# Earlier start and deeper PSUM buffering for operand selection in the exact recurrent products

A Trainium2 kernel in raw Bass, reviewed for correctness before it was run.

## The reference

~~~python
import numpy as np
import jax
import jax.numpy as jnp
def _softmax(x, axis=-1):
    return jax.nn.softmax(x, axis=axis)
def _gelu(x):
    return jax.nn.gelu(x, approximate=True)
def _silu(x):
    return jax.nn.silu(x)
def _sigmoid(x):
    return jax.nn.sigmoid(x)
def _layernorm(x, axis=-1, eps=1e-05):
    m = jnp.mean(x, axis=axis, keepdims=True)
    v = jnp.var(x, axis=axis, keepdims=True)
    return (x - m) / jnp.sqrt(v + eps)
def _scatter_add(tgt, idx, src, axis=0):
    return tgt.at[idx].add(src)
def _segment_sum(src, seg, n):
    return jax.ops.segment_sum(src, seg, n)
kernel_name = 'mk_adaln_ffn_d1_seqx_r4_020e3a'
def setup_inputs(seed: int=0):
    np.random.seed(seed)
    _w = jnp.asarray
    def _rec_inputs():
        import jax
        import jax.numpy as jnp
        _rk = jax.random.key(seed)
        x = -1.394e-06 + 0.9999 * jax.random.normal(jax.random.fold_in(_rk, 1), (64, 64, 512), jnp.float32)
        _lenS = 64 - jax.random.randint(jax.random.fold_in(_rk, 7), (64,), 0, max(1, 64 // 4) + 1, jnp.int32)
        _lenS2 = 64 - jax.random.randint(jax.random.fold_in(_rk, 8), (64,), 0, max(1, 64 // 4) + 1, jnp.int32)
        cond_2048 = -0.00499425 + 1.0058 * jax.random.normal(jax.random.fold_in(_rk, 11), (64, 512), jnp.float32)
        return (x, cond_2048)
    x, cond_2048 = _rec_inputs()
    def _L0_cond_setup():
        import jax, jax.numpy as jnp
        import numpy as np
        B, T, D = (16, 128, 512)
        key = jax.random.key(seed)
        k0, k1, k2, k3 = jax.random.split(key, 4)
        scale = 1.0 / np.sqrt(D)
        return {'initial_state': jax.random.normal(k0, (B, D), jnp.float32), 'inputs': jax.random.normal(k1, (B, T, D), jnp.float32), 'W_ih': jax.random.normal(k2, (D, 3 * D), jnp.float32) * scale, 'W_hh': jax.random.normal(k3, (D, 3 * D), jnp.float32) * scale, 'b_ih': jnp.zeros((3 * D,), jnp.float32), 'b_hh': jnp.zeros((3 * D,), jnp.float32)}
    _L0_cond_all = _L0_cond_setup()
    _L0_cond_in = {k: v for k, v in _L0_cond_all.items() if k in ('W_ih', 'W_hh', 'b_ih', 'b_hh')}
    del _L0_cond_all
    def _L0_ffn_setup():
        import jax, jax.numpy as jnp
        import numpy as np
        FP8_MAX = 448.0
        GLOBAL_DIV = 448.0 * 6.0
        def _fp8(x):
            return x.astype(jnp.float8_e4m3fn).astype(jnp.float32)
        def _reorder_quantize_x(x, idx):
            scale = jnp.max(jnp.abs(x)) / GLOBAL_DIV
            xr = (x / scale)[:, idx]
            scale_x = jnp.max(jnp.abs(xr), axis=1, keepdims=True) / FP8_MAX
            qx = _fp8(xr / scale_x)
            return (qx, scale_x, scale)
        def _qlinear(qx, scale_x, scale, W, idx, out_idx=None):
            Wr = W[:, idx]
            w_scale = jnp.max(jnp.abs(Wr), axis=1, keepdims=True) / FP8_MAX
            qw = _fp8(Wr / w_scale)
            y = qx * scale_x @ (qw * w_scale).T * scale
            if out_idx is not None:
                y = y[:, out_idx]
            return y
        key = jax.random.key(seed)
        ks = jax.random.split(key, 6)
        B, S, H, I = (2, 256, 512, 1408)
        return {'x': jax.random.normal(ks[0], (B, S, H), jnp.float32), 'w_gate': jax.random.normal(ks[1], (I, H), jnp.float32) * 0.02, 'w_up': jax.random.normal(ks[2], (I, H), jnp.float32) * 0.02, 'w_down': jax.random.normal(ks[3], (H, I), jnp.float32) * 0.02, 'up_reorder_index': jax.random.permutation(ks[4], jnp.arange(H, dtype=jnp.int64)), 'down_reorder_index': jax.random.permutation(ks[5], jnp.arange(I, dtype=jnp.int64))}
    _L0_ffn_all = _L0_ffn_setup()
    _L0_ffn_in = {k: v for k, v in _L0_ffn_all.items() if k in ('w_gate', 'w_up', 'w_down', 'up_reorder_index', 'down_reorder_index')}
    del _L0_ffn_all
    return {'x': x, 'cond_2048': cond_2048, 'L0_cond_W_ih': _L0_cond_in['W_ih'], 'L0_cond_W_hh': _L0_cond_in['W_hh'], 'L0_cond_b_ih': _L0_cond_in['b_ih'], 'L0_cond_b_hh': _L0_cond_in['b_hh'], 'L0_ffn_w_gate': _L0_ffn_in['w_gate'], 'L0_ffn_w_up': _L0_ffn_in['w_up'], 'L0_ffn_w_down': _L0_ffn_in['w_down'], 'L0_ffn_up_reorder_index': _L0_ffn_in['up_reorder_index'], 'L0_ffn_down_reorder_index': _L0_ffn_in['down_reorder_index']}
def reference(x, cond_2048, L0_cond_W_ih, L0_cond_W_hh, L0_cond_b_ih, L0_cond_b_hh, L0_ffn_w_gate, L0_ffn_w_up, L0_ffn_w_down, L0_ffn_up_reorder_index, L0_ffn_down_reorder_index):
    import jax
    import jax.numpy as jnp
    def _L0_cond_ref(initial_state, inputs, W_ih, W_hh, b_ih, b_hh):
        import jax, jax.numpy as jnp
        import numpy as np
        B, T, D = (16, 128, 512)
        def cell(h, x):
            gi = x @ W_ih + b_ih
            gh = h @ W_hh + b_hh
            i_r, i_z, i_n = jnp.split(gi, 3, axis=-1)
            h_r, h_z, h_n = jnp.split(gh, 3, axis=-1)
            r = jax.nn.sigmoid(i_r + h_r)
            z = jax.nn.sigmoid(i_z + h_z)
            n = jnp.tanh(i_n + r * h_n)
            h_new = (1.0 - z) * n + z * h
            return (h_new, h_new)
        xs = jnp.swapaxes(inputs, 0, 1)
        _, hs = jax.lax.scan(cell, initial_state, xs)
        return jnp.swapaxes(hs, 0, 1)
    def _L0_ffn_ref(x, w_gate, w_up, w_down, up_reorder_index, down_reorder_index):
        import jax, jax.numpy as jnp
        import numpy as np
        FP8_MAX = 448.0
        GLOBAL_DIV = 448.0 * 6.0
        def _fp8(x):
            return x.astype(jnp.float8_e4m3fn).astype(jnp.float32)
        def _reorder_quantize_x(x, idx):
            scale = jnp.max(jnp.abs(x)) / GLOBAL_DIV
            xr = (x / scale)[:, idx]
            scale_x = jnp.max(jnp.abs(xr), axis=1, keepdims=True) / FP8_MAX
            qx = _fp8(xr / scale_x)
            return (qx, scale_x, scale)
        def _qlinear(qx, scale_x, scale, W, idx, out_idx=None):
            Wr = W[:, idx]
            w_scale = jnp.max(jnp.abs(Wr), axis=1, keepdims=True) / FP8_MAX
            qw = _fp8(Wr / w_scale)
            y = qx * scale_x @ (qw * w_scale).T * scale
            if out_idx is not None:
                y = y[:, out_idx]
            return y
        B, S, H = x.shape
        xf = x.reshape(B * S, H)
        qx, sx, sc = _reorder_quantize_x(xf, up_reorder_index)
        g = _qlinear(qx, sx, sc, w_gate, up_reorder_index, out_idx=down_reorder_index)
        u = _qlinear(qx, sx, sc, w_up, up_reorder_index, out_idx=down_reorder_index)
        t = jax.nn.silu(g) * u
        qt, st, sct = _reorder_quantize_x(t, down_reorder_index)
        y = _qlinear(qt, st, sct, w_down, down_reorder_index)
        return y.reshape(B, S, H)
    x = x + _L0_ffn_ref(_L0_cond_ref(cond_2048, x, L0_cond_W_ih, L0_cond_W_hh, L0_cond_b_ih, L0_cond_b_hh), L0_ffn_w_gate, L0_ffn_w_up, L0_ffn_w_down, L0_ffn_up_reorder_index, L0_ffn_down_reorder_index)
    return x
_drawn_inputs = setup_inputs
def setup_inputs(seed=0):
    import zlib
    import numpy as np
    out = dict(_drawn_inputs(seed))
    spreads = {'L0_cond_b_ih': (0.0, 0.8), 'L0_cond_b_hh': (0.0, 0.8)}
    factors = {'cond_2048': 8.0,
     'L0_cond_W_ih': 3.775,
     'L0_cond_W_hh': 7.742,
     'L0_ffn_w_gate': 3.531,
     'L0_ffn_w_up': 3.677,
     'L0_ffn_w_down': 3.524}
    for name, (base, spread) in spreads.items():
        noise = np.random.default_rng([zlib.crc32(name.encode()), seed]).standard_normal(out[name].shape)
        drawn = base * np.exp(spread * noise) if base else spread * noise
        out[name] = jnp.asarray(drawn.astype(out[name].dtype))
    for name, factor in factors.items():
        out[name] = (out[name] * factor).astype(out[name].dtype)
    return out
~~~

## The kernel before

This version passed the check below.

Parts that the change does not touch are left out, as marked.

~~~python
import struct
from contextlib import ExitStack
import concourse.bass as bass
from concourse import mybir
ALU = mybir.AluOpType
ACT = mybir.ActivationFunctionType
AX = mybir.AxisListType.X
F32 = mybir.dt.float32
BF16 = mybir.dt.bfloat16
F16 = mybir.dt.float16
I16 = mybir.dt.int16
I32 = mybir.dt.int32
P = 128
FP8_MAX = 448.0
FP8_MIN_NORMAL_EXP = -6
GRID_SHIFT = 20
GRID = float(2 ** GRID_SHIFT)
GRID_FLOOR = 1.5 * 2.0 ** (FP8_MIN_NORMAL_EXP + GRID_SHIFT)
EXP_MASK = 0x7F80
HALF_BIT = 0x0040
COUNT_SCALE = 1.0 / 16
EXACT = 8
X_FINE, H_FINE = 2, 4
X_SUMS = 4
PRODUCTS = ((0, 0), (0, 1), (1, 0), (1, 1), (2, 0), (2, 1), (3, 0), (3, 1), (4, 1), (5, 1), (6, 1), (7, 1))
CUT_FROM = 5
PIECE_TOP = 2.0 ** 10
PEAK_MIN = 2.0 ** -60
ROUND = 1.5 * 2.0 ** 23
COARSE = 2.0 ** 5
GRID_UP = ROUND * COARSE
GRID_ONE = ROUND
GRID_DOWN = ROUND / COARSE
EXP32_MASK = 0x7F800000
HIGH12_MASK = -4096
BK = 16
BUFS = 4
PAIR = 2
SK = 8
W3, WX, W1, W2, W0, W00 = range(6)
W_KINDS = 6
A0, A1, A2, A1H, A3, A2H = range(6)
A_KINDS = 6
LOW_ROWS = (A0, A1, A0, A0, A2, A2, A1H, A3)
LOW_LOADS = ((0, W3, 5), (5, W1, 3))
WHOLE_ROWS = (A0, A1)
WHOLE_LOAD = (W0, 2)
SUM_ROWS = (A1H, A2H, A0, A0, A1H, A0, A1H, A0)
SUM_LOADS = ((0, W2, 2), (2, W3, 6))
HIGH_ONE = 2.0 ** 15
SOLO = 3
EXP_LO, EXP_HI = -87.80000305175781, 88.72
LOG2E, LN2_HI, LN2_LO = 1.4426950216293335, 0.693359375, -0.00021219444170128554
EXP_POLY = (0.00019875691214110702, 0.001398199936375022, 0.008333452045917511, 0.04166579619050026, 0.1666666567325592, 0.5)
TANH_MAX = 7.998811721801758
TANH_NUM = (-2.7607683663038313e-16, 2.0001879384549948e-13, -8.604671836165423e-11, 5.122297253024044e-08, 1.4857223504805006e-05, 0.0006372619536705315, 0.004893524572253227)
TANH_DEN = (1.1982583600911312e-06, 0.00011853470641653985, 0.0022684347350150347, 0.0048935250379145145)
TANH_SMALL = 0.0003999999607913196
EL_OPS = 204
WEAVE = 10
TEMPS = 24
# ... lines 62 to 66 left out
FIRST_PARTS = {first: halves(first) for first in (TANH_NUM[0], TANH_DEN[0])}
def need(eng, semaphore, value):
    if not isinstance(value, int) or value > 0:
        eng.wait_ge(semaphore, value)
def build(nc, x, cond, w_ih, w_hh, b_ih, b_hh, w_gate, w_up, w_down, up_idx, dn_idx, out):
    B, T, D = x.shape
    I = w_gate.shape[0]
    G3 = 3 * D
    KD = D // P
    KI = I // P
    HALF = D // 2
    NT = T * B // P
    NPAIR = T // 2
    BODY = 4
    CH = [(o, min(512, I - o)) for o in range(0, I, 512)]
    assert B == 64 and D == 512 and I % P == 0 and T % BODY == 0 and len(CH) == 3
    WS = COUNT_SCALE ** -1 / FP8_MAX ** 2
    ctx = ExitStack()
    with ctx:
        def sb(name, shape, dt=F32):
            return ctx.enter_context(nc.sbuf_tensor(name, shape, dt))
        def sem(name):
            return ctx.enter_context(nc.semaphore(name))
        psum = ctx.enter_context(nc.psum_tensor("psum", [P, 8, 512], F32))
        all_states = nc.dram_tensor("all_states", [T, B, D], F32, kind="Internal").ap()
        NBK = D // BK
        SUBS = BK // SK
        UC = G3 // 2 // 2
        OPERANDS = 4
        PB = P // BK
        Q = 32
        WHOLE_KINDS = len(WHOLE_ROWS)
        LOW_SEL = B - SK
        WHOLE_SEL = (WHOLE_KINDS - 1) * SK
        with ExitStack() as ex:
            def esb(name, shape, dt=F32):
                return ex.enter_context(nc.sbuf_tensor(name, shape, dt))
            ex_ident = esb("ex_ident", [P, P])
            w_rows = nc.dram_tensor("w_rows", [2 * NBK, SUBS * W_KINDS * SK, G3], F16, kind="Internal").ap()
# ... lines 106 to 116 left out
            PLAIN = EXACT - X_SUMS
            gates_plain = esb("gates_plain", [P, PLAIN, 2 * UC])
            with ExitStack() as sx:
                def ssb(name, shape, dt=F32):
                    return sx.enter_context(nc.sbuf_tensor(name, shape, dt))
                def ssem(name):
                    return sx.enter_context(nc.semaphore(name))
                CHUNKS = 2 * KD
# ... lines 125 to 164 left out
                SCALE_LINKS = 7
                with nc.Block() as block:
                    def write_rows(eng, n, sub):
                        for q in range(PB):
                            at = q * BK + sub * SK
# ... lines 170 to 189 left out
                    @block.gpsimd
                    def _(pool):
                        nc.gpsimd.memset(ex_ident[:], 0.0).then_inc(id_z, 1)
                        pool.wait_ge(id_z, 1)
                        nc.gpsimd.affine_select(out=ex_ident[:], in_=ex_ident[:], compare_op=ALU.not_equal, fill=1.0,
                                                base=0, pattern=[[-1, P]], channel_multiplier=1).then_inc(id_ok, 1)
# ... lines 196 to 218 left out
                    def _(v):
# ... lines 220 to 263 left out
                        for c in range(CHUNKS):
                            v.wait_ge(raw_in[c], 16)
                            nc.vector.tensor_reduce(mxs[:, c:c + 1], raw[:, c, :], AX, ALU.max, apply_absolute_value=True).then_inc(max_done, 1)
                        nc.vector.memset(peaks[:], 0.0).then_inc(pks, 1)
                        v.wait_ge(pks, 1)
                        v.wait_ge(x_max_in, 32)
                        nc.vector.tensor_reduce(peaks[0:B, 2:3], x_flat[0:B, 0:EXACT * D], AX, ALU.max, apply_absolute_value=True).then_inc(pks, 1)
                        nc.vector.tensor_reduce(peaks[B:2 * B, 3:4], x_flat[B:2 * B, 0:D], AX, ALU.max, apply_absolute_value=True).then_inc(pks, 1)
                        v.wait_ge(max_done, CHUNKS)
                        for m in range(2):
# ... lines 274 to 310 left out
                    def _(pe):
                        pe.wait_ge(id_ok, 1)
                        pe.wait_ge(pks, 6)
                        nc.tensor.transpose(ps_k[0:OPERANDS, 0:P], peaks[:], ex_ident[:]).then_inc(peak_turned, 1)
                        pe.wait_ge(spread_ok, 1)
                        nc.tensor.matmul(ps_k[:, P:P + OPERANDS], ones4[:], spread[:], start=True, stop=True).then_inc(spread_mm, 1)
                        pe.wait_ge(x_max_in, 32)
                        for j in range(2):
# ... lines 319 to 335 left out
            with ExitStack() as sx:
                def ssb(name, shape, dt=F32):
                    return sx.enter_context(nc.sbuf_tensor(name, shape, dt))
                def ssem(name):
                    return sx.enter_context(nc.semaphore(name))
# ... lines 341 to 358 left out
                selected = [ssem("selected_x"), ssem("selected_h")]
                placed = [ssem("placed_x"), ssem("placed_h")]
                placed_second = ssem("placed_second")
                w_in = [ssem(f"w_in{b}") for b in range(BUFS)]
                whole_in = [ssem(f"whole_in{b}") for b in range(PAIR)]
                whole_ok = ssem("whole_ok")
                hot_ok = ssem("hot_ok")
                run_ok = [ssem("run_ok0"), ssem("run_ok1")]
                base_v = [ssem("base_v0"), ssem("base_v1")]
                base_a = [ssem("base_a0"), ssem("base_a1")]
                gates_ok = [ssem("gates_x"), ssem("gates_h")]
                el = ssem("elementwise")
                state_ok = ssem("state_ok")
                state_out = ssem("state_out")
                run = [[psum[:, 2 * m + u, 0:UC] for u in range(2)] for m in range(2)]
                SEL_BANKS = (6, 7)
                ps_a = [[psum[:, SEL_BANKS[m], (2 + j) * P:(3 + j) * P] for j in range(2)] for m in range(2)]
                ps_a_both = [psum[:, SEL_BANKS[m], 2 * P:4 * P] for m in range(2)]
                AHEAD = (0, BUFS)
                LOADED = 16 * 4
                WHOLE_LOADED = 16 * 2 * SUBS * 2
                def fine(i):
                    t, m = PRODUCTS[i]
                    return t < (X_FINE, H_FINE)[m]
                def fine_no(i):
                    return sum(fine(n) for n in range(i))
                def places(i):
                    return 2 * PB if fine(i) else PB
                def placed_by(i):
                    return sum(places(n) for n in range(i) if PRODUCTS[n][1] == PRODUCTS[i][1])
                def second_by(i):
                    return sum(places(n) for n in range(i))
                def block_no(i, c):
                    return i * NBK + c
                def bufs(i):
                    return PAIR if fine(i) else BUFS
                def loaded_before(i, buf):
                    return sum(NBK // bufs(n) * LOADED for n in range(i) if buf < bufs(n))
                def emptied(i, c):
                    return block_no(i, c) + BUFS - bufs(i) + 1
                def blocks(eng, i, block):
                    with eng.Fori(0, NBK // bufs(i)) as n:
                        for b in range(bufs(i)):
                            block(n * bufs(i) + b, b)
                def renewals(eng, renew):
                    with eng.Fori(0, NBK // PAIR - 1) as n:
                        for b in range(PAIR):
                            renew(n * PAIR + (b + 1), (b + 1) % PAIR)
                    renew(NBK - 1, (NBK - 1) % PAIR)
                with nc.Block() as block:
                    @block.sync
                    def _(sp):
                        def load_x(t):
                            for half in range(2):
                                sp.dma_start(a_in[half * B:(half + 1) * B, 0, :],
                                             x[:, t:t + 1, half * HALF:(half + 1) * HALF].rearrange("b t d -> b (t d)")).then_inc(x_in, 16)
                        load_x(0)
# ... lines 416 to 443 left out
                        for i, (t, m) in enumerate(PRODUCTS):
                            if m == 1 and t + 1 < X_SUMS:
                                sp.wait_ge(turned[0], t + 1)
                                load_x(t + 1)
                            weights(i)
                            if m == 1 and t > 0:
                                store_state(t - 1)
                        store_state(EXACT - 1)
                        sp.wait_ge(state_out, 32 * EXACT)
                        sp.wait_ge(x_in, 32 * X_SUMS)
                    @block.gpsimd
                    def _(pool):
                        nc.gpsimd.memset(low_hot[:, 0, 0, 0:1], 0.0).then_inc(hot_ok, 1)
                        def one_hots(i):
                            m = PRODUCTS[i][1]
                            def make(c, buf):
                                pool.wait_ge(placed[m], placed_by(i) + places(i))
                                pool.wait_ge(placed_second, second_by(i) + places(i))
                                pool.wait_ge(hot_ok, block_no(i, c) + 1)
                                pool.wait_ge(run_ok[1], emptied(i, c))
                                if fine(i):
                                    nc.gpsimd.tensor_tensor(
                                        whole_hot[:, buf].rearrange("p s k c -> p (s k) c"),
                                        whole_a[:, bass.ds(c, 1), :].to_broadcast([P, 2 * BK, B]),
                                        whole_mask[:].rearrange("p s k -> p (s k)").unsqueeze(2).to_broadcast([P, 2 * BK, B]),
                                        ALU.mult).then_inc(whole_ok, 1)
                                    pool.wait_ge(whole_ok, block_no(fine_no(i), c) + 1)
                                nc.gpsimd.tensor_tensor(
                                    low_hot[:, buf].rearrange("p (s k) b -> p s k b", s=SUBS),
                                    low_a[:, bass.ds(c, 1), :, :].rearrange("p a s b -> p (a s) b").unsqueeze(2).to_broadcast([P, SUBS, SK, B]),
                                    sum_mask[:].unsqueeze(1).unsqueeze(3).to_broadcast([P, SUBS, SK, B]),
                                    ALU.mult).then_inc(hot_ok, 1)
                            blocks(pool, i, make)
                        for i, (t, m) in enumerate(PRODUCTS):
                            if m == 1 or t < X_FINE:
                                one_hots(i)
                    def picked(n, rows):
                        return psum[rows, SEL_BANKS[n % 2], 0:KD * B].rearrange("p (g b) -> p g b", b=B)
                    def pick_of(i, n):
                        return (n // 2, n % 2) if fine(i) else (n, 0)
                    @block.scalar
                    def _(a):
                        for part in range(2):
                            own = slice(part * B, part * B + Q)
                            for bq in range(2):
                                nc.scalar.activation(whole_a[own, :, bq * Q:(bq + 1) * Q], ex_ident[own, own].unsqueeze(1).to_broadcast([Q, NBK, Q]),
                                                     ACT.Copy, scale=HIGH_ONE)
                        def place(i):
                            m = PRODUCTS[i][1]
                            for n in range(places(i)):
                                a.wait_ge(selected[m], placed_by(i) + n + 1)
                                group, whole = pick_of(i, n)
                                if whole:
                                    last = nc.scalar.activation(whole_a[Q:2 * Q, group::PB, :], picked(n, slice(Q, 2 * Q)), ACT.Copy)
                                else:
                                    for part in range(2):
                                        last = nc.scalar.activation(low_a[part * B:(part + 1) * B, group::PB, 0, :], picked(n, slice(0, B)), ACT.Copy)
                                last.then_inc(placed[m], 1)
                        def bases(i):
                            m = PRODUCTS[i][1]
# ... lines 504 to 516 left out
                        def x_one_hots(i):
                            def make(c, buf):
                                a.wait_ge(placed_second, second_by(i) + places(i))
                                a.wait_ge(hot_ok, block_no(i, c) + 1)
                                a.wait_ge(run_ok[1], emptied(i, c))
# ... lines 522 to 527 left out
                        for i, (t, m) in enumerate(PRODUCTS):
# ... lines 529 to 531 left out
                            elif m == 0:
                                a.wait_ge(placed[0], placed_by(i) + places(i))
                                x_one_hots(i)
                    @block.tensor
                    def _(pe):
                        def cols(half, u):
                            return slice((u * 2 + half) * UC, (u * 2 + half + 1) * UC)
                        nc.tensor.matmul(psum[:, 7, 0:UC], zeros[:], zero_row[:], start=True, stop=True).then_inc(run_ok[1], BUFS)
                        def fine_chain(i):
                            m, fine_count = PRODUCTS[i][1], fine_no(i)
                            rows = [slice(u * B, (u + 1) * B) for u in range(2)]
                            def add_whole(u, buf, sign, kk):
                                for j in range(4):
                                    last = nc.tensor.matmul(run[m][u][j * Q:(j + 1) * Q, :], whole_hot[rows[u], buf, sign, kk, j % 2 * Q:(j % 2 + 1) * Q],
                                                            whole_w[rows[u], buf, j // 2, j % 2, :],
                                                            start=False, stop=True, skip_group_check=True)
                                return last
                            def add_low(u, buf, kk):
                                for j in range(4):
                                    at = (kk // SK * 2 + j // 2) * UC
                                    nc.tensor.matmul(run[m][u][j * Q:(j + 1) * Q, :], low_hot[rows[u], buf, kk, j % 2 * Q:(j % 2 + 1) * Q],
                                                     low_w[rows[u], buf, at:at + UC],
                                                     start=False, stop=True, skip_group_check=True)
                            for u in range(2):
                                for j in range(4):
                                    nc.tensor.matmul(run[m][u][j * Q:(j + 1) * Q, :], zeros[:, 0:Q], zero_row[:], start=True, stop=True, skip_group_check=True)
                            def term(kk, u, more=()):
                                pairs = ((kk, u), *more)
                                for k, side in pairs:
                                    add_whole(side, k // BK, 1, k % BK)
                                for k, side in pairs:
                                    add_low(side, k // BK, k % BK)
                                for k, side in pairs:
                                    last = add_whole(side, k // BK, 0, k % BK)
                                    if k % BK == BK - 1:
                                        last.then_inc(run_ok[side], 1)
                            first_base = block_no(fine_count, 0) + 1
                            def based(u, ready):
                                pe.wait_ge(base_v[u], first_base)
                                pe.wait_ge(base_v[u], ready)
                                pe.wait_ge(base_a[u], ready)
                            with pe.Fori(0, NBK // PAIR) as n:
                                for buf in range(PAIR):
                                    c = n * PAIR + buf
                                    first = buf * BK
                                    ready = (block_no(fine_count, c) + 1)
                                    w_ready = (n * LOADED + (loaded_before(i, buf) + LOADED))
                                    whole_ready = (n * WHOLE_LOADED + (fine_count * (NBK // PAIR) + 1) * WHOLE_LOADED)
                                    hot_ready = (block_no(i, c) + 2)
                                    for value in (ready, w_ready, whole_ready, hot_ready):
                                        pe.compute_val(value)
                                    based(0, ready)
                                    pe.wait_ge(w_in[buf], w_ready)
                                    pe.wait_ge(whole_in[buf], whole_ready)
                                    pe.wait_ge(hot_ok, hot_ready)
                                    for kk in range(SOLO):
                                        term(first + kk, 0)
                                    based(1, ready)
                                    for kk in range(SOLO, BK):
                                        term(first + kk, 0, ((first + kk - SOLO, 1),))
                                    for kk in range(BK - SOLO, BK):
                                        term(first + kk, 1)
                        def sum_chain(i):
                            m = PRODUCTS[i][1]
                            for u in range(2):
                                for half in range(2):
                                    nc.tensor.matmul(run[m][u][half * B:(half + 1) * B, :], zeros[:, 0:B], zero_row[:], start=True, stop=True, skip_group_check=True)
                            with pe.Fori(0, NBK // BUFS) as n:
                                for buf in range(BUFS):
                                    w_ready = n * LOADED + (loaded_before(i, buf) + LOADED)
                                    hot_ready = block_no(i, n * BUFS + buf) + 2
                                    for value in (w_ready, hot_ready):
                                        pe.compute_val(value)
                                    pe.wait_ge(hot_ok, block_no(i, 0) + 2)
                                    pe.wait_ge(w_in[buf], w_ready)
                                    pe.wait_ge(hot_ok, hot_ready)
                                    for kk in range(BK):
                                        for u in range(2):
                                            for half in range(2):
                                                own = slice(u * B, (u + 1) * B)
                                                at = (kk // SK * 2 + half) * UC
                                                last = nc.tensor.matmul(run[m][u][half * B:(half + 1) * B, :], low_hot[own, buf, kk, :], low_w[own, buf, at:at + UC],
                                                                        start=False, stop=True, skip_group_check=True)
                                            if kk == BK - 1:
                                                last.then_inc(run_ok[u], 1)
                        def turn(t, m):
                            if m == 0:
                                pe.wait_ge(x_in, 32 * (t + 1))
                            else:
                                pe.wait_ge(h0_in, 32)
                                need(pe, state_ok, t)
                            need(pe, a_split_ok[m], t)
                            for j in range(2):
                                last = nc.tensor.transpose(ps_a[m][j], a_in[:, m, j * P:(j + 1) * P], ex_ident[:])
                            last.then_inc(turned[m], 1)
                        def pick(i):
                            t, m = PRODUCTS[i]
                            pe.wait_ge(a_split_ok[m], t + 1)
                            need(pe, gates_ok[m], t * 2)
                            for n in range(places(i)):
                                group, whole = pick_of(i, n)
                                if whole:
                                    shift, kinds, pick_rows = WHOLE_SEL, WHOLE_ROWS, whole_sel[:, group]
                                else:
                                    shift, kinds, pick_rows = LOW_SEL, LOW_ROWS if fine(i) else SUM_ROWS, low_sel[:, group]
                                if n >= 2:
                                    pe.wait_ge(placed[m], placed_by(i) + n - 1)
                                    pe.wait_ge(placed_second, second_by(i) + n - 1)
                                for row, kind in enumerate(kinds):
                                    last = nc.tensor.matmul(psum[:, SEL_BANKS[n % 2], 0:KD * B], pick_rows[:, shift - row * SK:shift - row * SK + P],
                                                            a_split[:, kind, m * KD:(m + 1) * KD].rearrange("p g b -> p (g b)"),
                                                            start=row == 0, stop=row == len(kinds) - 1)
                                last.then_inc(selected[m], 1)
                            pe.wait_ge(placed[m], placed_by(i) + places(i))
                            pe.wait_ge(placed_second, second_by(i) + places(i))
                        turn(0, 0)
                        for i, (t, m) in enumerate(PRODUCTS):
                            if m == 1 and t > 0:
                                turn(t, 1)
                            pick(i)
                            if i == 0:
                                turn(0, 1)
                            elif m == 1 and t + 1 < X_SUMS:
                                turn(t + 1, 0)
                            if fine(i):
                                fine_chain(i)
                            else:
                                sum_chain(i)
                    @block.vector
                    def _(v):
                        vt, vs = nc.vector.tensor_tensor, nc.vector.tensor_scalar
                        CUTS = 10
# ... lines 664 to 687 left out
                        def place_second(i):
                            m = PRODUCTS[i][1]
                            for n in range(places(i)):
                                v.wait_ge(selected[m], placed_by(i) + n + 1)
                                group, whole = pick_of(i, n)
                                if whole:
                                    last = nc.vector.tensor_copy(whole_a[B + Q:2 * B, group::PB, :], picked(n, slice(B + Q, 2 * B)))
                                else:
                                    for part in range(2):
                                        last = nc.vector.tensor_copy(low_a[part * B:(part + 1) * B, group::PB, 1, :], picked(n, slice(B, 2 * B)))
                                last.then_inc(placed_second, 1)
                        def first_bases():
                            for u in range(2):
# ... lines 701 to 721 left out
                        def gate_values(i):
                            m = PRODUCTS[i][1]
                            for u in range(2):
                                v.wait_ge(run_ok[u], block_no(i, NBK) + AHEAD[u])
                                nc.vector.scalar_tensor_tensor(by_half((gates_x, gates_h)[m][:])[:, u], run[m][u].rearrange("p (g c) -> p g c", g=3), unscale[:, m:m + 1],
                                                               by_half(bias[:, m, :])[:, u], ALU.mult, ALU.add).then_inc(gates_ok[m], 1)
                        def alternate(one, other):
                            live = [one, other]
# ... lines 730 to 735 left out
                        def elementwise(t):
# ... lines 737 to 745 left out
                            tt, ts, stt = nc.vector.tensor_tensor, nc.vector.tensor_scalar, nc.vector.scalar_tensor_tensor
                            v.wait_ge(gates_ok[0], 2 * min(t + 1, X_SUMS))
                            v.wait_ge(gates_ok[1], 2 * (t + 1))
                            gi, gh = gates_x[:] if t < X_SUMS else gates_plain[:, t - X_SUMS, :], gates_h[:]
                            NS = slice(2 * HALF, 3 * HALF)
                            T_ = [tmp[:, j, :] for j in range(TEMPS)]
# ... lines 752 to 828 left out
                            def fma(dst, a, a_n, b, bh, bl, c, temps, name, done=None):
# ... lines 830 to 854 left out
                                yield
                            def fma_number(dst, first, b, bh, bl, c, temps, name):
                                ah, al, p_, s_, u_, v_ = temps
                                first_h, first_l = FIRST_PARTS[first]
# ... lines 859 to 1011 left out
        NCOL = 2 * KI + KD
# ... lines 1013 to 1016 left out
        row_scratch = nc.dram_tensor("row_scratch", [KD + KI + NCOL, P], F32, kind="Internal").ap()
        with ExitStack() as sx:
            def ssb(name, shape, dt=F32):
                return sx.enter_context(nc.sbuf_tensor(name, shape, dt))
            def ssem(name):
                return sx.enter_context(nc.semaphore(name))
# ... lines 1023 to 1065 left out
            with nc.Block() as block:
# ... lines 1067 to 1093 left out
                @block.gpsimd
                def _(pool):
                    nc.gpsimd.memset(ident[:], 0.0).then_inc(ident_z, 1)
                    pool.wait_ge(ident_z, 1)
                    nc.gpsimd.affine_select(out=ident[:], in_=ident[:], compare_op=ALU.not_equal, fill=1.0,
                                            base=0, pattern=[[-1, P]], channel_multiplier=1).then_inc(ident_ok, 1)
                    nc.gpsimd.iota(colno_i[:], pattern=[[P, KI]], base=0, channel_multiplier=1).then_inc(colno_ok, 1)
                    pool.wait_ge(dcol_in, 16)
                    for m, w in enumerate((w_gate, w_up)):
                        for c in range(KI):
# ... lines 1104 to 1109 left out
                def _(v):
# ... lines 1111 to 1133 left out
                    def quantise_head(raw, mask, cols, scale_col, m, done, before):
                        need(v, q_ok, before)
                        nc.vector.tensor_tensor(masked[:, cols], raw, mask, ALU.mult).then_inc(masked_ok, 1)
                        v.wait_ge(masked_ok, done + 1)
                        nc.vector.tensor_reduce(wmx[:, m:m + 1], masked[:, cols], AX, ALU.max, apply_absolute_value=True).then_inc(wmx_ok, 1)
                        v.wait_ge(wmx_ok, done + 1)
                        nc.vector.tensor_scalar(scale_col, wmx[:, m:m + 1], WS, None, ALU.mult).then_inc(wscale_ok, 1)
# ... lines 1141 to 1176 left out
                def _(a):
                    def values(cols, m, done):
                        a.wait_ge(max_ok, 2 * (done + 1))
                        nc.scalar.activation(val[:, cols], masked[:, cols], ACT.Copy, scale=wsc[:, m, 0:1]).then_inc(val_ok, 1)
                        nc.scalar.activation(vb[:, cols], masked[:, cols], ACT.Copy, scale=wsc[:, m, 1:2]).then_inc(val_ok, 1)
                    def copy_out(dst, first, blocks, bank, done):
                        a.wait_ge(qt_ok, done + 1)
                        for b in range(blocks):
# ... lines 1185 to 1203 left out
                def _(pe):
                    pe.wait_ge(ident16_ok, 1)
                    pe.wait_ge(cnt_ok, 1)
                    nc.tensor.transpose(psT[0:KD + KI, 0:P], used[:], ident[:]).then_inc(cols_t, 1)
                    def turn(o, w, bank):
                        for b in range(w // P):
# ... lines 1210 to 1226 left out
                    pe.wait_ge(trow_ok, 1)
                    nc.tensor.transpose(psT[0:NCOL, 0:P], wcol[:], ident[:]).then_inc(cols_t, 1)
        with ExitStack() as sx:
            def ssb(name, shape, dt=F32):
                return sx.enter_context(nc.sbuf_tensor(name, shape, dt))
            def ssem(name):
                return sx.enter_context(nc.semaphore(name))
# ... lines 1234 to 1329 left out
            FIRST_TURN = 8
            ROUNDS = (T - EXACT) // BODY
            PAIRS = BODY // 2
            def all_rounds(eng, work):
                work(0, False)
                work(1, False)
# ... lines 1336 to 1350 left out
            with nc.Block() as block:
# ... lines 1352 to 1410 left out
                def _(pe):
# ... lines 1412 to 1458 left out
                    def turn_t_first(t):
                        pe.wait_ge(tq_ok, t + 1)
                        pe.wait_ge(qhT_ok, min(t + 3, NT) if isinstance(t, int) else t + 3)
                        for b in range(FIRST_TURN):
                            last = nc.tensor.transpose(ps_q[:, b * P:(b + 1) * P], q[:, b * P:(b + 1) * P], ident16[:])
# ... lines 1464 to 1630 left out
                @block.gpsimd
                def _(pool):
                    def times_up(t, c):
                        o, w = CH[c]
                        s = slice(o, o + w)
                        pool.wait_ge(silu_ok, 3 * t + c + 1)
                        pool.wait_ge(gu_ok, 3 * t + c + 1)
                        need(pool, tval_ok, 2 * t)
                        nc.gpsimd.tensor_tensor(t_t[:, s], u_t[:, s], silu_t[:, s], ALU.mult).then_inc(t_ok, 1)
                    def add_residual(t):
                        pool.wait_ge(ys_ok, t + 1)
                        pool.wait_ge(xres_in, 32 * (t + 1))
                        need(pool, out_w, 32 * t)
                        nc.gpsimd.tensor_tensor(y_t, ys, x_t, ALU.add).then_inc(y_ok, 1)
                    def tile_work(t, buf, loaded):
                        if live(t):
                            times_up(t, 0)
                        if live(t + 2):
                            pool.wait_ge(tile_in[buf], loaded)
                            need(pool, hval_ok, 2 * (t + 2))
                            nc.gpsimd.tensor_tensor(hm, h_tile[buf], up_used, ALU.mult).then_inc(hm_ok, 1)
# ... lines 1652 to 1656 left out
                    for t in range(2):
                        pool.wait_ge(tile_in[t], 16)
                        need(pool, hval_ok, 2 * t)
                        nc.gpsimd.tensor_tensor(hm, h_tile[t], up_used, ALU.mult).then_inc(hm_ok, 1)
# ... lines 1661 to 1668 left out
                def _(v):
                    def state_max(t):
                        v.wait_ge(hm_ok, t + 1)
                        nc.vector.tensor_reduce(hmx[:], hm, AX, ALU.max, apply_absolute_value=True).then_inc(hmx_ok, 1)
                        v.wait_ge(hmx_ok, t + 1)
                        nc.vector.reciprocal(hinv[:], hmx[:]).then_inc(hinv_ok, 1)
# ... lines 1675 to 1716 left out
                    def t_max(t):
                        v.wait_ge(t_ok, 3 * (t + 1))
                        need(v, keep_t, t)
                        nc.vector.tensor_reduce(mx[:], t_t, AX, ALU.max, apply_absolute_value=True).then_inc(tmx_ok, 1)
                        v.wait_ge(tmx_ok, t + 1)
                        nc.vector.reciprocal(inv[:], mx[:]).then_inc(tinv_ok, 1)
# ... lines 1723 to 1790 left out
_INS = ['x', 'cond_2048', 'L0_cond_W_ih', 'L0_cond_W_hh', 'L0_cond_b_ih', 'L0_cond_b_hh', 'L0_ffn_w_gate', 'L0_ffn_w_up',
        'L0_ffn_w_down', 'L0_ffn_up_reorder_index', 'L0_ffn_down_reorder_index']
def kernel(**inputs):
# ... lines 1794 to 1799 left out
    for name in _INS:
        a = _np.ascontiguousarray(inputs[name])
        arrays[f"in_{name}"] = a
        args.append(nc.dram_tensor(f"in_{name}", a.shape, _mybir.dt.from_np(a.dtype), kind="ExternalInput").ap())
    out = nc.dram_tensor("out_y", inputs['x'].shape, F32, kind="ExternalOutput").ap()
# ... lines 1805 to 1807 left out
~~~

## The change

The change overlaps the selection of the split operands with the building of one-hot operands and with the accumulation chains. Selections rotate over four PSUM banks instead of two. GpSimd starts each of the first eight blocks as soon as that block's group has been placed, and TensorE no longer waits for every placement at the end of `pick`. Clearing the running sums becomes one full-height matmul per side, issued ahead of the selections.

~~~diff
--- before.py
+++ after.py
@@ -370,9 +370,11 @@
                 el = ssem("elementwise")
                 state_ok = ssem("state_ok")
                 state_out = ssem("state_out")
                 run = [[psum[:, 2 * m + u, 0:UC] for u in range(2)] for m in range(2)]
-                SEL_BANKS = (6, 7)
+                SEL_BANKS = (6, 7, 4, 5)
+                SELS = len(SEL_BANKS)
+                FIRST = P // BK
                 ps_a = [[psum[:, SEL_BANKS[m], (2 + j) * P:(3 + j) * P] for j in range(2)] for m in range(2)]
                 ps_a_both = [psum[:, SEL_BANKS[m], 2 * P:4 * P] for m in range(2)]
                 AHEAD = (0, BUFS)
                 LOADED = 16 * 4
@@ -395,12 +397,17 @@
                 def loaded_before(i, buf):
                     return sum(NBK // bufs(n) * LOADED for n in range(i) if buf < bufs(n))
                 def emptied(i, c):
                     return block_no(i, c) + BUFS - bufs(i) + 1
-                def blocks(eng, i, block):
-                    with eng.Fori(0, NBK // bufs(i)) as n:
+                def blocks(eng, i, block, first=0):
+                    for c in range(first):
+                        block(c, c % bufs(i))
+                    with eng.Fori(first // bufs(i), NBK // bufs(i)) as n:
                         for b in range(bufs(i)):
                             block(n * bufs(i) + b, b)
+                def placed_for(i, c):
+                    groups = c + 1 if isinstance(c, int) and c < FIRST else FIRST
+                    return groups * (places(i) // FIRST)
                 def renewals(eng, renew):
                     with eng.Fori(0, NBK // PAIR - 1) as n:
                         for b in range(PAIR):
                             renew(n * PAIR + (b + 1), (b + 1) % PAIR)
@@ -456,10 +463,10 @@
                         nc.gpsimd.memset(low_hot[:, 0, 0, 0:1], 0.0).then_inc(hot_ok, 1)
                         def one_hots(i):
                             m = PRODUCTS[i][1]
                             def make(c, buf):
-                                pool.wait_ge(placed[m], placed_by(i) + places(i))
-                                pool.wait_ge(placed_second, second_by(i) + places(i))
+                                pool.wait_ge(placed[m], placed_by(i) + placed_for(i, c))
+                                pool.wait_ge(placed_second, second_by(i) + placed_for(i, c))
                                 pool.wait_ge(hot_ok, block_no(i, c) + 1)
                                 pool.wait_ge(run_ok[1], emptied(i, c))
                                 if fine(i):
                                     nc.gpsimd.tensor_tensor(
@@ -472,14 +479,14 @@
                                     low_hot[:, buf].rearrange("p (s k) b -> p s k b", s=SUBS),
                                     low_a[:, bass.ds(c, 1), :, :].rearrange("p a s b -> p (a s) b").unsqueeze(2).to_broadcast([P, SUBS, SK, B]),
                                     sum_mask[:].unsqueeze(1).unsqueeze(3).to_broadcast([P, SUBS, SK, B]),
                                     ALU.mult).then_inc(hot_ok, 1)
-                            blocks(pool, i, make)
+                            blocks(pool, i, make, FIRST)
                         for i, (t, m) in enumerate(PRODUCTS):
                             if m == 1 or t < X_FINE:
                                 one_hots(i)
                     def picked(n, rows):
-                        return psum[rows, SEL_BANKS[n % 2], 0:KD * B].rearrange("p (g b) -> p g b", b=B)
+                        return psum[rows, SEL_BANKS[n % SELS], 0:KD * B].rearrange("p (g b) -> p g b", b=B)
                     def pick_of(i, n):
                         return (n // 2, n % 2) if fine(i) else (n, 0)
                     @block.scalar
                     def _(a):
@@ -551,11 +558,8 @@
                                     at = (kk // SK * 2 + j // 2) * UC
                                     nc.tensor.matmul(run[m][u][j * Q:(j + 1) * Q, :], low_hot[rows[u], buf, kk, j % 2 * Q:(j % 2 + 1) * Q],
                                                      low_w[rows[u], buf, at:at + UC],
                                                      start=False, stop=True, skip_group_check=True)
-                            for u in range(2):
-                                for j in range(4):
-                                    nc.tensor.matmul(run[m][u][j * Q:(j + 1) * Q, :], zeros[:, 0:Q], zero_row[:], start=True, stop=True, skip_group_check=True)
                             def term(kk, u, more=()):
                                 pairs = ((kk, u), *more)
                                 for k, side in pairs:
                                     add_whole(side, k // BK, 1, k % BK)
@@ -592,11 +596,8 @@
                                     for kk in range(BK - SOLO, BK):
                                         term(first + kk, 1)
                         def sum_chain(i):
                             m = PRODUCTS[i][1]
-                            for u in range(2):
-                                for half in range(2):
-                                    nc.tensor.matmul(run[m][u][half * B:(half + 1) * B, :], zeros[:, 0:B], zero_row[:], start=True, stop=True, skip_group_check=True)
                             with pe.Fori(0, NBK // BUFS) as n:
                                 for buf in range(BUFS):
                                     w_ready = n * LOADED + (loaded_before(i, buf) + LOADED)
                                     hot_ready = block_no(i, n * BUFS + buf) + 2
@@ -625,26 +626,26 @@
                                 last = nc.tensor.transpose(ps_a[m][j], a_in[:, m, j * P:(j + 1) * P], ex_ident[:])
                             last.then_inc(turned[m], 1)
                         def pick(i):
                             t, m = PRODUCTS[i]
+                            need(pe, gates_ok[m], t * 2)
+                            for u in range(2):
+                                nc.tensor.matmul(run[m][u], zeros[:], zero_row[:], start=True, stop=True, skip_group_check=True)
                             pe.wait_ge(a_split_ok[m], t + 1)
-                            need(pe, gates_ok[m], t * 2)
                             for n in range(places(i)):
                                 group, whole = pick_of(i, n)
                                 if whole:
                                     shift, kinds, pick_rows = WHOLE_SEL, WHOLE_ROWS, whole_sel[:, group]
                                 else:
                                     shift, kinds, pick_rows = LOW_SEL, LOW_ROWS if fine(i) else SUM_ROWS, low_sel[:, group]
-                                if n >= 2:
-                                    pe.wait_ge(placed[m], placed_by(i) + n - 1)
-                                    pe.wait_ge(placed_second, second_by(i) + n - 1)
+                                if n >= SELS:
+                                    pe.wait_ge(placed[m], placed_by(i) + n - SELS + 1)
+                                    pe.wait_ge(placed_second, second_by(i) + n - SELS + 1)
                                 for row, kind in enumerate(kinds):
-                                    last = nc.tensor.matmul(psum[:, SEL_BANKS[n % 2], 0:KD * B], pick_rows[:, shift - row * SK:shift - row * SK + P],
+                                    last = nc.tensor.matmul(psum[:, SEL_BANKS[n % SELS], 0:KD * B], pick_rows[:, shift - row * SK:shift - row * SK + P],
                                                             a_split[:, kind, m * KD:(m + 1) * KD].rearrange("p g b -> p (g b)"),
                                                             start=row == 0, stop=row == len(kinds) - 1)
                                 last.then_inc(selected[m], 1)
-                            pe.wait_ge(placed[m], placed_by(i) + places(i))
-                            pe.wait_ge(placed_second, second_by(i) + places(i))
                         turn(0, 0)
                         for i, (t, m) in enumerate(PRODUCTS):
                             if m == 1 and t > 0:
                                 turn(t, 1)
~~~

## The check

The check is the build for the chip, then a run in the instruction-level simulator with its race detector on. The run must end, and the outputs must be finite and agree with the reference within bounds. The ways it can end:

A. it passes
B. a data race: two accesses to the same memory (SBUF, PSUM or DRAM) that nothing orders, a PSUM bank conflict among them
C. a semaphore race: a wait that different increments can meet, or an increment or clear that is not ordered with a wait and can change what the wait sees
D. deadlock or hang: instructions wait on each other for ever, whether the build finds the cycle, the simulator stops, or the run times out
E. NaN or inf turns up in an output or on the way
F. wrong values: finite, but they differ from the reference by more than the check allows
G. a read of memory that was never written or still holds another tile's data, or an access out of bounds
H. the build refuses the kernel: no space, an operand or instruction that the hardware rules do not allow, or a check of the builder such as low-precision accumulation
I. the chip stops the program with an error

## The review, before the run

**One-hots on GpSimd.** Placement group g fills blocks g, g+8, g+16 and g+24 (`group::PB`, PB = 8). Block c < 8 therefore needs group c, and a count of placements made in order covers it with groups 0..c.
- `placed_for` gives `(c + 1) * (places(i) // FIRST)`, which is 2(c+1) for a fine product with 16 places and c+1 for a sum product with 8.
- Later blocks come from the Fori, are not `int`, and wait for all 16 or 8.
- Fori starts at 8 // 2 = 4 or 8 // 4 = 2, so block numbers and buffers continue without a gap.
- Every group still being written lies at other block indices than the block being read. Safe.

**Semaphore counts.**
- `placed[m]` is incremented only by ScalarE and `placed_second` only by VectorE, both in order.
- `hot_ok` and `run_ok` still advance by 32 per product, and `whole_ok` by 32 per fine product. With c = 0, `emptied` is 3 for a fine first product, against the 4 given initially.
- ScalarE's `x_one_hots` uses the default `first=0` and is unchanged. No cycle of waits found.

**Clearing `run`.**
- `need(pe, gates_ok[m], t * 2)` now stands before the zero matmul, so VectorE has read the previous gates.
- The output is [128, 384] in one bank, the shape that the initial bank-7 matmul already uses. `start=True` sets up all four quadrants. Safe.
- The old code gave the zeros no semaphore of their own, and the first bases do not read `run`.

**Selection banks within `pick`.** Selection n reuses the bank of n−4 and waits for n−3 placements from both readers. That is correct for n ≥ 4.

**Selection banks across products.** The first four selections have no local wait. The preceding chain waited on `hot_ok` for its last block, and that one-hot waited for all placements on both semaphores. Ordered transitively.

**Banks 4 and 5.** `run` takes 0–3, and nothing else shown in this block uses 4 or 5. The earlier phase is a separate Block.

**Transposes after `pick` (least trust).** `ps_a[m]` occupies columns 256:512 of `SEL_BANKS[m]`, so bank 6 for x and bank 7 for h. Selections occupy columns 0:256 of the same banks. The removed waits, `placed_by(i) + places(i)` and its `placed_second` twin, were what kept a following `turn` away from the last selection reads.
- All `pick` calls followed directly by a `turn` are fine products with 16 places. At n = 15 TensorE waits only for 15 − 4 + 1 = 12 placements, which covers selections 0..11.
- Selections 12 (bank 6), 13 (bank 7), 14 (bank 4) and 15 (bank 5) may still be being read.
- After product (0,0), `turn(0, 1)` transposes into bank 7 on all 128 partitions. Selection 13 is read there by ScalarE on partitions 32:64 and by VectorE on 96:128. The turn waits only for `h0_in`; its other `need` calls have value 0.
- After (0,1), (1,1) and (2,1), `turn(t + 1, 0)` transposes into bank 6. Selection 12 is read there by ScalarE on 0:64 and VectorE on 64:128. Its waits are `x_in` and an old `a_split_ok[0]`, and neither follows those reads.

The columns are disjoint, but the Trainium skill's PSUM page says that a TensorE write and a ScalarE or VectorE access to the same bank and quadrant collide whatever the addresses. Selections 14 and 15 give some slack in time when TensorE is the slower side. When the copies are slower, selection 15 is only two matmuls, and selection 12 costs each reader two copies of 256 columns. The transposes can then land during those reads. No semaphore closes the gap in either case.

Turns made before `pick` (`turn(t, 1)`, t > 0) follow a complete chain and are safe. Splits read `ps_a` before the next selection writes that bank, because `pick` waits for `a_split_ok[m]`.

**Numerics.** Order and operands of the accumulating matmuls are the same. If the bank collision were ignored, the values would match the earlier version.

Chances: A 31%, B 58%, C 3%, D 2%, E 1%, F 2%, G 1%, H 1%, I 1%.

Forecast: B

## The result

The version failed with a data race.

~~~text
PsumBankConflict: PSUM bank conflict (core 0): DVE READ(psum) and the earlier PE WRITE(psum) both use PSUM bank 7, partitions 96-127, and nothing orders them: the earlier instruction is PE instruction #169 and engine DVE is only synchronized with PE instructions through #157. Two engines may not access one 2048-byte PSUM bank within the same 32-partition quadrant at the same time, reads included and whether or not their bytes overlap (here partitions 0-127 on PE and 96-127 on DVE): the bank is one single-ported RAM per partition and the hardware does not arbitrate. On trn2 the NEFF runs to completion and NRT reports TRAINIUM_NC_ERROR_TYPE_PSUM_COLLISION (NRT_EXEC_COMPLETED_WITH_ERR, code 1004), a colliding read can return corrupted data and a colliding Activation or DVE write is mostly dropped; measured for every pairing of a PE write, an Activation read or write and a DVE read or write in one block, clean across quadrants and across banks. Order the two with a semaphore wait, or put them on different banks. (neuron-cc's scheduler fences such pairs, in a pass concourse does not run; Tile serializes the accesses to each PSUM bank.)
Prior Instruction I-4060 :  PE Matmult out=[dt.float32@psum_set+3968:[[4096, 128], [1, 128]]] in=[dt.float32@ex_ident_set:[[128, 128], [1, 128]], dt.float32@a_in_set+384:[[512, 128], [1, 128]]] start_tensor_calc=True stop_tensor_calc=True is_transpose=True tile_size=(128, 128) tile_position=(0, 0)  update:S[turned_h]++1
Current Instruction I-11767 : DVE TensorCopy wait:S[selected_x]>=14 out=[dt.float16@whole_a_set+196992:[[2048, 32], [512, 4], [1, 64]]] in=[dt.float32@psum_set+396800:[[4096, 32], [1, 256]]]  update:S[placed_second]++1
~~~

## The repair

A later version passed the same check. Against the failing version:

~~~diff
--- before.py
+++ after.py
@@ -365,23 +365,24 @@
                 hot_ok = ssem("hot_ok")
                 run_ok = [ssem("run_ok0"), ssem("run_ok1")]
                 base_v = [ssem("base_v0"), ssem("base_v1")]
                 base_a = [ssem("base_a0"), ssem("base_a1")]
                 gates_ok = [ssem("gates_x"), ssem("gates_h")]
                 el = ssem("elementwise")
                 state_ok = ssem("state_ok")
                 state_out = ssem("state_out")
                 run = [[psum[:, 2 * m + u, 0:UC] for u in range(2)] for m in range(2)]
-                SEL_BANKS = (6, 7, 4, 5)
+                SEL_BANKS = (4, 5, 6)
+                TURN_BANK = 7
                 SELS = len(SEL_BANKS)
                 FIRST = P // BK
-                ps_a = [[psum[:, SEL_BANKS[m], (2 + j) * P:(3 + j) * P] for j in range(2)] for m in range(2)]
-                ps_a_both = [psum[:, SEL_BANKS[m], 2 * P:4 * P] for m in range(2)]
+                ps_a = [[psum[:, TURN_BANK, (2 * m + j) * P:(2 * m + j + 1) * P] for j in range(2)] for m in range(2)]
+                ps_a_both = [psum[:, TURN_BANK, 2 * m * P:2 * (m + 1) * P] for m in range(2)]
                 AHEAD = (0, BUFS)
                 LOADED = 16 * 4
                 WHOLE_LOADED = 16 * 2 * SUBS * 2
                 def fine(i):
                     t, m = PRODUCTS[i]
                     return t < (X_FINE, H_FINE)[m]
                 def fine_no(i):
                     return sum(fine(n) for n in range(i))
                 def places(i):
~~~

## Why

**The lines.** The fault lies in one part of the change and one line that it left as it was, which combine.
- `pick` lost its last two waits, `pe.wait_ge(placed[m], placed_by(i) + places(i))` and the `placed_second` twin.
- The transpose output stayed in a selection bank: `ps_a = [[psum[:, SEL_BANKS[m], (2 + j) * P:(3 + j) * P] ...`. Columns 256:512 of banks 6 and 7 hold transposes, and columns 0:256 of the same banks hold selections.

**The two instructions.**
- The DVE copy waits for `selected_x` at 14. In product 0 that is `placed_by(0) + n + 1` with n = 13, an odd n and so a `whole` selection. `SEL_BANKS[13 % 4]` is bank 7. The PSUM offset agrees: 396800 = 96 × 4096 + 7 × 512, so partition 96, bank 7, column 0.
- The PE write is at offset 3968 = 7 × 512 + 384, bank 7, column 384. It reads `a_in` at 384 and updates `turned_h`. That is the second transpose (j = 1) of `turn(0, 1)`, called straight after `pick(0)`.

**The missing order.** The last placement wait TensorE makes in `pick(0)` is at n = 15. It asks for 15 − 4 + 1 = 12 placements, which covers selections 0 to 11. `turn(0, 1)` then waits only for `h0_in`, because both of its `need` values are 0. Nothing makes it wait for the readers of selections 12 to 15.

In the other direction, the DVE copy knows TensorE only up to the last matmul of selection 13. After that come 8 matmuls for selection 14, 2 for selection 15 and 2 transposes, 12 in all. The message's #157 and #169 differ by exactly 12.

By the same reading of the code, ScalarE's copy of selection 13 (partitions 32:64) is equally unordered. So is selection 12 in bank 6 against `turn(t + 1, 0)` after products (0,1), (1,1) and (2,1). The message shown reports one conflict, and none of these is in it.

**The repair.** `SEL_BANKS = (4, 5, 6)` and `TURN_BANK = 7` put transposes and selections in different banks. `ps_a` and `ps_a_both` move together, so writer and reader still agree. This cures the fault: the two accesses no longer share a RAM, and no order between them is needed. With `SELS` = 3 the wait `n - SELS + 1` becomes n − 2, which still covers the previous user of the same bank.

Bank 7 now holds both the x and the h transposes. Their order comes from lines already present: in TensorE's program, between one `turn` and the next on the other operand there is a `pick` that waits for `a_split_ok` of the first. The lines that read `ps_a` and raise `a_split_ok` are left out above. The passing run supports them.

All the changed lines of the repair hunk belong to the cure. The block-by-block `placed_for`, the `n % SELS` indexing and the hoisted clearing of `run` are not edited by the repair (only the depth of the rotation falls, from four to three) and passed with it, so nothing shows them at fault by themselves.

Restoring the two trailing waits with four selection banks should also order the pair, at the price of the overlap the change wanted; not run.

**Not settled.** No run shows how often the accesses would meet in time, or that the unreported pairs would be flagged.

## On a chip

Yes, whenever the transposes run while a selection in the same bank and quadrant is still being copied out. The Trainium skill's PSUM page says that a TensorE write and another engine's access in one bank and 32-partition quadrant raise a collision error even on disjoint columns, that the run ends with status 1004, and that colliding reads mostly return wrong data, which here would enter `whole_a` or `low_a`. Whether they overlap on a given run depends on timing that nothing shown measures.

## The review in hindsight

The review forecast B and named the very pair reported: "After product (0,0), `turn(0, 1)` transposes into bank 7 on all 128 partitions", with selection 13 read by VectorE on partitions 96 to 127. Three steps decided it. It asked what the removed waits had protected beyond the selections themselves. It counted that n = 15 proves only 12 placements. It applied the rule by bank and quadrant rather than by column.

One real flaw is that it then weighed time: "Selections 14 and 15 give some slack in time when TensorE is the slower side." The check asks whether anything orders the two, and the same paragraph of the review goes on to say that no semaphore "closes the gap in either case". In the simulated run the transpose even came before the copy. Having closed that question, 31% on a pass was too much.

## What to carry to other kernels

When a wait is removed, list everything that followed it in that engine's program, not only the loop it stood in: a trailing wait may protect the next use of the same bank by other code. Count what the last remaining wait proves; with a rotation of depth N whose wait covers just the slot's previous use, as here, it leaves the last N uses open. In PSUM do this per 2 KiB bank and 32-partition quadrant, since disjoint columns do not separate two engines. Where two purposes exchange no data, giving each its own bank takes away the bank conflict between them; the successive uses within each bank still have to be checked for order.
